# A change to a kernel

A Trainium2 kernel in raw Bass for eight cores. Each change is traced through the code before it is run; then its result is given, and at the end why.

## The inputs

The reference program's inputs, by name, type and shape, before any split over the cores:

~~~text
x: float32 [64, 128, 256]
ctx_1024: float32 [64, 128, 256]
mask_BxSxS2_ik1: int32 [64, 128, 128]
L0_attn_W_attn: float32 [256, 768]
L0_attn_b_attn: float32 [768]
L0_attn_W_proj: float32 [256, 256]
L0_attn_b_proj: float32 [256]
L0_attn_bias_table: float32 [32, 16]
L0_xattn_Wq: float32 [256, 256]
L0_xattn_Wk: float32 [256, 256]
L0_xattn_Wv: float32 [256, 256]
L0_xattn_Wo: float32 [256, 256]
L0_ffn_w_gate: float32 [704, 256]
L0_ffn_w_up: float32 [704, 256]
L0_ffn_w_down: float32 [256, 704]
~~~

## The kernel

This version passes the check below. Parts that the changes do not touch are left out, as marked.

~~~python
from contextlib import ExitStack
import numpy as np
import concourse.bass as bass
from concourse import mybir
F32 = mybir.dt.float32
F16 = mybir.dt.float16
BF16 = mybir.dt.bfloat16
I32 = mybir.dt.int32
ALU = mybir.AluOpType
ACT = mybir.ActivationFunctionType
AX_X = mybir.AxisListType.X
CORES = 8
P = 128
D = 256
KT = D // P
H = 16
DH = D // H
HB = 4
NB = H // HB
FF = 704
NCH = 4
CW = FF // NCH
FT = -(-FF // P)
FTAIL = FF - (FT - 1) * P
BLK = 16
VW = DH + 1
BUCKETS = 32
EPS = 1e-5
TINY = 1e-12
WS = 2.0 ** 6
MASKED = -float(2 ** 30)
FUTURE = -60000.0
SLOTS = 2 * NB
BEHIND = 2
PRODUCTS = ((0, 0), (0, 1), (1, 0))
STAGES = "LABCDE"
SKEW = {s: n for n, s in enumerate(STAGES)}
OF = {"L": "A", "A": "A", "B": "B"}
WORK = [("B", "k"), ("B", "yT"), ("B", "q"), ("C", "attT"), ("L", "xnT"), ("C", "proj"), ("B", "v"), ("E", "hT0"),
        ("E", "hT1"), ("L", "q"), ("L", "k"), ("B", "mT"), ("E", "down"), ("A", "ctxT"), ("A", "attT"), ("A", "proj"),
        ("L", "v"), ("L", "mT"), ("C", "xqT")]
UNITS = [("A", p) for p in range(NB)] + [("B", p) for p in range(NB)]
MAXIMA = [("B", p) for p in range(NB)] + [("L", p) for p in range(NB)]
GATE, UP, TAILS, DOWN = range(4)
FULL = FT - 1
BATCH_ROWS = {GATE: P, UP: P, TAILS: FTAIL, DOWN: P}
BATCH_COLS = {GATE: FULL * D, UP: FULL * D, TAILS: 2 * D, DOWN: KT * FF}
PIECES = [(GATE, 0), (GATE, 2), (UP, 0), (UP, 2), (UP, 4), (TAILS, 0), (DOWN, 0), (DOWN, 2), (DOWN, 4)]
QUANT_SLOTS = {GATE: (1, 1), UP: (1, 7), TAILS: (2, 5), DOWN: (3, 0)}
ROUND_SLOTS = {GATE: [(1, 2), (1, 4), (1, 6)], UP: [(2, 0), (2, 2), (2, 4)], TAILS: [(2, 5), (2, 6), (2, 7)],
               DOWN: [(3, 0), (3, 2), (3, 4)]}
PIECE_SLOTS = [(1, 7), (2, 0), (2, 5), (2, 6), (2, 7), (3, 1), (3, 5), (3, 6), (3, 7)]
def self_bias_buckets():
    d = np.arange(P)
    exact = BUCKETS // 2
    far = exact + (np.log(np.maximum(d, 1).astype(np.float32) / np.float32(exact)) / np.float32(np.log(128 / exact))
                   * np.float32(BUCKETS - exact)).astype(np.int32)
    bucket = np.where(d < exact, d, np.minimum(far, BUCKETS - 1))
    return (np.arange(BUCKETS)[:, None] == bucket[None, :]).astype(np.float32)
def decoder_layer(nc, x, ctx, mask, wqk_a, wv_a, wp_a, bqk_a, bv_a, bp_a, table, wqk_b, wv_b, wp_b,
                  w_gate, w_up, w_down, c_ident, c_bucket, c_parity, c_row, out):
    N = x.shape[0]
    STEPS = N + len(STAGES) - 1
    toeplitz = nc.dram_tensor("toeplitz", [P, H, P], F32, kind="Internal").ap()
    def active(t):
        return "".join(s for s in STAGES if 0 <= t - SKEW[s] < N)
    def before(uses, t, use):
        done = sum(1 for u in uses[:uses.index(use)] if u[0] in active(t))
        return sum(1 for k in range(t) for u in uses if u[0] in active(k)) + done
    with ExitStack() as stack:
        def sb(name, shape, dt=F32):
            return stack.enter_context(nc.sbuf_tensor(name, shape, dt))
        def pb(name):
            return stack.enter_context(nc.psum_tensor(name, [P, 512], F32))
        sems = {}
        def sem(name):
            if name not in sems:
                sems[name] = stack.enter_context(nc.semaphore(name))
            return sems[name]
        ident = sb("ident", [P, P])
        ident16 = sb("ident16", [P, P], F16)
        identb = sb("identb", [P, P], BF16)
        parity = sb("parity", [P, 2])
# ... lines 84 to 95 left out
        bqk = sb("bqk", [P, 2 * D], F16)
        minus16 = sb("minus16", [P, P], F16)
        bvc = sb("bvc", [P, KT])
        bvb = sb("bvb", [P, KT, P])
        bprow = sb("bprow", [1, D])
        bp = sb("bp", [P, D])
        table_sb = sb("table_sb", [BUCKETS, H])
        bucket_sb = sb("bucket_sb", [BUCKETS, P])
        toep = sb("toep", [H, 2 * P])
        bias32 = sb("bias32", [P, H * P])
        biasT_hi = sb("biasT_hi", [P, H, P], F16)
        biasT_lo = sb("biasT_lo", [P, H, P], F16)
        bias_q = sb("bias_q", [P, H, P], BF16)
        mlp = {b: sb(f"mlp{b}", [BATCH_ROWS[b], BATCH_COLS[b]]) for b in (GATE, UP, TAILS, DOWN)}
        wc = bias32[:, 0:KT * FF]
        wamax = sb("wamax", [P, KT * FF // BLK])
        wscale = sb("wscale", [P, KT * FF // BLK])
        winv = sb("winv", [P, KT * FF // BLK])
        wgu = sb("wgu", [P, 2, KT, 2, FF], F16)
        wd = sb("wd", [P, 2, FT, D], F16)
        xt = sb("xt", [P, N, D])
# ... lines 117 to 125 left out
        seen = sb("seen", [P, N])
# ... lines 127 to 160 left out
        hqT = sb("hqT", [P, 2, FT, P], F16)
        work = [pb("work0"), pb("work1")]
        score = [pb("score0"), pb("score1")]
        scoreT = [pb("scoreT0"), pb("scoreT1")]
        pv = pb("pv")
        gu = pb("gu")
        def gu_bank(b, c):
            return pv if b == N - 1 and c % 2 else gu
        def work_of(use):
            return WORK.index(use) % 2
        def work_used(t, use):
            return before([u for u in WORK if work_of(u) == work_of(use)], t, use)
        def units_before(t, s, p):
            return before(UNITS, t, (s, p))
        def maxima_before(t, s, p):
            return before(MAXIMA, t, (s, p))
        def pv_used(t, s):
            return before(["A", "B"], t, s)
        ATTENTION_WEIGHTS = (("A", "qk", wqk_a), ("A", "v", wv_a), ("A", "p", wp_a),
                             ("B", "qk", wqk_b), ("B", "v", wv_b), ("B", "p", wp_b))
        def as_f32(a):
            return a.bitcast(F32)
# ... lines 183 to 204 left out
        def pieces_at(t, u):
            return [n for n in range(len(PIECES)) if PIECE_SLOTS[n] == (t, u)]
        def batches_at(t, u):
            return [b for b in (GATE, UP, TAILS, DOWN) if QUANT_SLOTS[b] == (t, u)]
        block = stack.enter_context(nc.Block())
        @block.sync
        def _(sp):
            sp.dma_start(xt[:, 0, :], x[0]).then_inc(sem("x0_in"), 16)
            for dst, src in ((ident, c_ident), (table_sb, table), (bucket_sb, c_bucket)):
                sp.dma_start(dst[:], src).then_inc(sem("table_in"), 16)
            def load_weight(n):
                s, w, src = ATTENTION_WEIGHTS[n]
                sp.dma_start(raw[s, w][:, :, :], src.rearrange("(k p) n -> p k n", p=P)).then_inc(sem(f"in_{w}_{s}"), 16)
            load_weight(0)
            for dst, src in ((parity, c_parity), (rowf, c_row), (bprow, bp_a)):
                sp.dma_start(dst[:], src).then_inc(sem("consts_in"), 16)
            sp.wait_ge(sem("bqk_clear"), 1)
            for r in (0, DH):
                sp.dma_start(bqk_raw[r:r + 1, :], bqk_a.rearrange("(o n) -> o n", o=1)).then_inc(sem("consts_in"), 16)
            sp.dma_start(bvc[:, :], bv_a.rearrange("(c p) -> p c", p=P), allow_slow_non_contiguous=True)\
                .then_inc(sem("consts_in"), 16)
            sp.wait_ge(sem("toep_ready"), 1)
            rows = bass.AP(toep[:, :].tensor, P, [[2 * P, H], [-1, P], [1, P]])
            sp.dma_start(toeplitz.rearrange("s h t -> h s t"), rows).then_inc(sem("toep_out"), 16)
            load_weight(1)
            load_weight(2)
            sp.wait_ge(sem("toep_out"), 16)
            sp.dma_start(bias32[:, :], toeplitz.rearrange("s h t -> s (h t)")).then_inc(sem("bias_in"), 16)
            sp.dma_start(xt[:, 1:N, :], x[1:N].rearrange("b p d -> p b d")).then_inc(sem("x_in"), 16)
            for b, src in ((GATE, w_gate), (UP, w_up)):
                sp.dma_start(mlp[b][:, :].rearrange("p (r d) -> p r d", d=D),
                             src[0:FULL * P].rearrange("(r p) d -> p r d", p=P)).then_inc(sem(f"mlp_in{b}"), 16)
            sp.dma_start(ctxt[:, :, :], ctx.rearrange("b p d -> p b d")).then_inc(sem("ctx_in"), 16)
            sp.dma_start(maskt[:, :, :], mask.rearrange("b p s -> p b s")).then_inc(sem("mask_in"), 16)
            load_weight(3)
            for a, src in enumerate((w_gate, w_up)):
                sp.dma_start(mlp[TAILS][:, a * D:(a + 1) * D], src[FULL * P:FF]).then_inc(sem(f"mlp_in{TAILS}"), 16)
            sp.dma_start(mlp[DOWN][:, :].rearrange("p (m f) -> p m f", m=KT),
                         w_down.rearrange("(m p) f -> p m f", p=P)).then_inc(sem(f"mlp_in{DOWN}"), 16)
            load_weight(4)
            load_weight(5)
            for t in range(STEPS):
                if "E" in active(t):
                    b = t - SKEW["E"]
                    sp.wait_ge(sem(f"work{work_of(('E', 'down'))}_free"), work_used(t, ("E", "down")) + 1)
                    sp.dma_start(out[b], outt[:, b % 2, :]).then_inc(sem(f"stored{b % 2}"), 16)
            for n in range(2):
                sp.wait_ge(sem(f"stored{n}"), 16 * ((N + 1 - n) // 2))
        @block.gpsimd
        def _(pool):
            nc.gpsimd.memset(bqk_raw[:, :], 0.0).then_inc(sem("bqk_clear"), 1)
            nc.gpsimd.memset(minus16[:, :], -1.0).then_inc(sem("pool_consts"), 1)
            nc.gpsimd.memset(toep[:, :], FUTURE).then_inc(sem("toep_clear"), 1)
            nc.gpsimd.memset(minus_half[:, :], -0.5).then_inc(sem("pool_consts"), 1)
            nc.gpsimd.memset(minus_one[:, :], -1.0).then_inc(sem("pool_consts"), 1)
            nc.gpsimd.memset(eps[:, :], EPS).then_inc(sem("pool_consts"), 1)
            nc.gpsimd.memset(ones1[:, :], 1.0).then_inc(sem("pool_consts"), 1)
            for s in "AB":
                nc.gpsimd.memset(vaug[s][:, :, :, :], 0.0).then_inc(sem("vaug_clear"), 1)
                nc.gpsimd.memset(negmax[s][:, :, :], 0.0).then_inc(sem("pool_consts"), 1)
            pool.wait_ge(sem("vaug_clear"), 2)
            for s in "AB":
                nc.gpsimd.memset(vaug[s][:, 0, :, DH:VW], 1.0).then_inc(sem("pool_consts"), 1)
            pool.wait_ge(sem("pool_consts"), 9)
            def rsqrt_of_variance(s, b):
                pool.wait_ge(sem(f"{s}_mv"), b + 1)
                nc.gpsimd.tensor_tensor(veps[s][:, :], mv[s][:, 1:2], eps[:, :], ALU.add).then_inc(sem(f"{s}_veps"), 1)
                if s != "C":
                    nc.gpsimd.tensor_tensor(nmean[s][:, :], mv[s][:, 0:1], minus_one[:, :], ALU.mult)\
                        .then_inc(sem(f"{s}_nmean"), 1)
                pool.wait_ge(sem(f"{s}_veps"), b + 1)
                nc.gpsimd.tensor_tensor(rstd[s][:, :], veps[s][:, :], minus_half[:, :], ALU.pow)\
                    .then_inc(sem(f"{s}_rstd"), 1)
# ... lines 278 to 280 left out
                if s == "A":
                    pool.wait_ge(sem("A_rstd"), b + 1)
                    pool.wait_ge(sem("seen"), 1)
                    nc.gpsimd.tensor_tensor(rseen[:, :], rstd["A"][:, :], seen[:, b:b + 1], ALU.mult).then_inc(sem("A_rseen"), 1)
                    scale, ready = rseen, "A_rseen"
                pool.wait_ge(sem(ready), b + 1)
                pool.wait_ge(sem(f"{s}_nmean"), b + 1)
                nc.gpsimd.tensor_tensor(nmr[s][:, :], nmean[s][:, :], scale[:, :], ALU.mult).then_inc(sem(f"{s}_nmr"), 1)
            def add_projection_bias(b):
                pool.wait_ge(sem("L_xn"), b + 1)
                pool.wait_ge(sem("bp_ready"), 1)
                nc.gpsimd.tensor_tensor(xt[:, b, :], xt[:, b, :], bp[:, :], ALU.add).then_inc(sem("L_xbias"), 1)
# ... lines 293 to 306 left out
            def round_batch(b, part):
                round_units("wq", b, mlp[b][:, :], wc[0:BATCH_ROWS[b], 0:BATCH_COLS[b]], mlp[b][:, :], wscale, part)
            def weight_remainder(n):
                s, w, _ = ATTENTION_WEIGHTS[n]
                pool.wait_ge(sem("w_hi"), n + 1)
                nc.gpsimd.tensor_scalar(raw[s, w][:, :, :], raw[s, w][:, :, :], WS, None, ALU.mult).then_inc(sem("w_scaled"), 1)
                pool.wait_ge(sem("w_scaled"), n - 2)
                nc.gpsimd.tensor_tensor(split[s, w][:, 1, :, :], raw[s, w][:, :, :], split[s, w][:, 0, :, :],
                                        ALU.subtract).then_inc(sem(f"split_{s}"), 1)
            def probabilities_lo(t, s, p):
                k, u = units_before(t, s, p), UNITS.index((s, p))
                pool.wait_ge(sem("probs"), k + 1)
                if k >= 4:
                    pool.wait_ge(sem("pv_done"), k - 3)
                nc.gpsimd.tensor_tensor(probs_lo[:, u % 4, :], probs[:, u % 2, :], probs_hi[:, u % 4, :],
                                        ALU.subtract).then_inc(sem("probs_lo"), 1)
            def round_x(b, part):
                round_units("xq", b, xqy[:, :], xc[:, :], xq[:, :], xscale, part)
            def round_h(b, part):
                round_units("hq", b, hh[b % 2], hc, hq, hscale, part)
# ... lines 327 to 350 left out
                    if t == 1 and u in (0, 1):
                        weight_remainder(3 + u)
                    if t == 1 and u == 4:
                        weight_remainder(5)
        @block.scalar
        def _(act):
            act.wait_ge(sem("table_in"), 16 * 3)
            nc.scalar.activation(ident16[:, :], ident[:, :], ACT.Copy).then_inc(sem("act_consts"), 1)
            nc.scalar.activation(identb[:, :], ident[:, :], ACT.Copy).then_inc(sem("act_consts"), 1)
            def weight_leading(n):
                s, w, _ = ATTENTION_WEIGHTS[n]
                act.wait_ge(sem(f"in_{w}_{s}"), 16)
                nc.scalar.activation(split[s, w][:, 0, :, :], raw[s, w][:, :, :], ACT.Copy, scale=WS).then_inc(sem("w_hi"), 1)
            def normalise(s, b, dst, src):
                scale = rstd["L"] if s == "L" else rseen
                act.wait_ge(sem(f"{s}_nmr"), b + 1)
                nc.scalar.activation(dst, src, ACT.Identity, bias=nmr[s][:, 0:1], scale=scale[:, 0:1])\
                    .then_inc(sem(f"{s}_xn"), 1)
            def take_piece(n):
                act.wait_ge(sem("wT_up"), n + 1)
                for bank, dst in pieces_of(n)[1]:
                    last = nc.scalar.activation(dst(0), bank, ACT.Copy, scale=WS)
                last.then_inc(sem("wT_hi"), 1)
            def take(t, use, dst, scale=1.0):
                n = work_of(use)
                act.wait_ge(sem(f"work{n}_full"), work_used(t, use) + 1)
                nc.scalar.activation(dst.rearrange("p k t -> p (k t)"), work[n][:, 0:dst.shape[1] * P], ACT.Copy, scale=scale)\
                    .then_inc(sem("%s_%s_hi" % use), 1)
            def take_q(t, s):
                n = work_of((s, "q"))
                act.wait_ge(sem(f"work{n}_full"), work_used(t, (s, "q")) + 1)
                act.wait_ge(sem("qscale"), 1)
                for e in range(2):
                    nc.scalar.activation(qm[OF[s]][:, e, 0].rearrange("p c t -> p (c t)"), work[n][:, 0:2 * P], ACT.Copy,
                                         scale=qscale[:, e:e + 1]).then_inc(sem(f"{s}_q_hi"), 1)
            def take_v(t, s):
                n = work_of((s, "v"))
                act.wait_ge(sem(f"work{n}_full"), work_used(t, (s, "v")) + 1)
                nc.scalar.activation(vaug[OF[s]][:, 0, :, 0:DH], work[n][:, 0:D].rearrange("p (h w) -> p h w", w=DH),
                                     ACT.Copy, scale=1.0 / WS).then_inc(sem(f"{s}_v_hi"), 1)
            def take_mT(t, s):
                n = work_of((s, "mT"))
                act.wait_ge(sem(f"work{n}_full"), work_used(t, (s, "mT")) + 1)
                nc.scalar.activation(mT[OF[s]][:, :], work[n][:, 0:P // 2].bitcast(BF16), ACT.Copy)\
                    .then_inc(sem(f"work{n}_free"), 1)
            def tanh_chunk(b, c):
                n = NCH * b + c
                act.wait_ge(sem("gu_full"), n + 1)
                if n >= 2:
                    act.wait_ge(sem("gu_free"), n - 1)
                nc.scalar.activation(th[:, c % 2, :], gu_bank(b, c)[:, 0:CW], ACT.Tanh, scale=0.5 / WS).then_inc(sem("C_th"), 1)
            def exps(t, s, p):
                k, u = units_before(t, s, p), UNITS.index((s, p))
                act.wait_ge(sem("scoreT_full"), k + 1)
                if k >= 4:
                    act.wait_ge(sem("pv_done"), k - 3)
                nc.scalar.activation(probs_hi[:, u % 4, :], scoreT[u % 2][:, :], ACT.Exp).then_inc(sem("probs_hi"), 1)
                if k >= 2:
                    act.wait_ge(sem("probs_lo"), k - 1)
                nc.scalar.activation(probs[:, u % 2, :], scoreT[u % 2][:, :], ACT.Exp).then_inc(sem("probs"), 1)
            weight_leading(0)
            act.wait_ge(sem("consts_in"), 16 * 6)
            nc.scalar.activation(row[:, :, :], rowf[:, :, :], ACT.Copy).then_inc(sem("act_consts"), 1)
            for n in (1, 2):
                weight_leading(n)
            for t in range(STEPS):
                now = active(t)
                for u in range(SLOTS):
# ... lines 419 to 467 left out
        def _(dve):
            def by_block(a, width):
                return a[:, 0:width].rearrange("p (n k) -> p n k", k=BLK)
            def spread(a, rows, width):
                return a[0:rows, 0:width // BLK].unsqueeze(2).to_broadcast([rows, width // BLK, BLK])
            def to_units(name, n, v, amax, scale, inv, factor):
                rows, width = v.shape
                blocks = width // BLK
                nc.vector.tensor_reduce(amax[0:rows, 0:blocks], by_block(v, width), AX_X, ALU.max,
                                        apply_absolute_value=True).then_inc(sem(f"{name}_amax"), 1)
                dve.wait_ge(sem(f"{name}_amax"), n + 1)
                nc.vector.tensor_scalar(scale[0:rows, 0:blocks], amax[0:rows, 0:blocks], 1.0 / 6.0, factor * TINY,
                                        ALU.mult, ALU.max).then_inc(sem(f"{name}_scale"), 1)
                dve.wait_ge(sem(f"{name}_scale"), n + 1)
                nc.vector.reciprocal(inv[0:rows, 0:blocks], scale[0:rows, 0:blocks]).then_inc(sem(f"{name}_inv"), 1)
                dve.wait_ge(sem(f"{name}_inv"), n + 1)
                nc.vector.scalar_tensor_tensor(by_block(v, width), by_block(v, width), 1.0 - 2.0 ** -23,
                                               spread(inv, rows, width), ALU.mult, ALU.mult).then_inc(sem(f"{name}_y"), 1)
            def round_constant(name, n, v, c):
                dve.wait_ge(sem(f"{name}_y"), n + 1)
                nc.vector.tensor_scalar(c.bitcast(I32), v.bitcast(I32), 0x7F800000, None, ALU.bitwise_and)\
                    .then_inc(sem(f"{name}_exp"), 1)
                dve.wait_ge(sem(f"{name}_exp"), n + 1)
                nc.vector.tensor_scalar(c, c, 1.0, 1.5 * 2 ** 22, ALU.max, ALU.mult).then_inc(sem(f"{name}_c"), 1)
            def quantise_batch(b):
                rows, cols = BATCH_ROWS[b], BATCH_COLS[b]
                dve.wait_ge(sem(f"mlp_in{b}"), 32 if b == TAILS else 16)
                if b == GATE:
                    dve.wait_ge(sem("bias_lo"), 1)
                else:
                    dve.wait_ge(sem("wq_done"), b)
                to_units("wq", b, mlp[b][:, :], wamax, wscale, winv, 1.0)
                round_constant("wq", b, mlp[b][:, :], wc[0:rows, 0:cols])
            def piece_remainders(n):
                dve.wait_ge(sem("wT_hi"), n + 1)
                for bank, dst in pieces_of(n)[1]:
                    last = nc.vector.scalar_tensor_tensor(dst(1), bank, WS, dst(0), ALU.mult, ALU.subtract)
                last.then_inc(sem("wT_copied"), 1)
            def weight_remainder(n):
                s, w, _ = ATTENTION_WEIGHTS[n]
                dve.wait_ge(sem("w_hi"), n + 1)
                nc.vector.scalar_tensor_tensor(split[s, w][:, 1, :, :], raw[s, w][:, :, :], WS, split[s, w][:, 0, :, :],
                                               ALU.mult, ALU.subtract).then_inc(sem(f"split_{s}"), 1)
            def moments(s, b, src):
                nc.vector.bn_stats(stats[s][:, :], src).then_inc(sem(f"{s}_stats"), 1)
                dve.wait_ge(sem(f"{s}_stats"), b + 1)
                nc.vector.bn_aggr(mv[s][:, :], stats[s][:, :]).then_inc(sem(f"{s}_mv"), 1)
            def rest(t, use, hl, scale=1.0):
                n = work_of(use)
                dve.wait_ge(sem("%s_%s_hi" % use), t - SKEW[use[0]] + 1)
                hi, lo = hl(0), hl(1)
                nc.vector.scalar_tensor_tensor(lo.rearrange("p k t -> p (k t)"), work[n][:, 0:lo.shape[1] * P], scale,
                                               hi.rearrange("p k t -> p (k t)"), ALU.mult, ALU.subtract)\
                    .then_inc(sem(f"work{n}_free"), 1)
            def rest_v(t, s):
                n = work_of((s, "v"))
                dve.wait_ge(sem(f"{s}_v_hi"), t - SKEW[s] + 1)
                nc.vector.scalar_tensor_tensor(vaug[OF[s]][:, 1, :, 0:DH], work[n][:, 0:D].rearrange("p (h w) -> p h w", w=DH),
                                               1.0 / WS, vaug[OF[s]][:, 0, :, 0:DH], ALU.mult, ALU.subtract)\
                    .then_inc(sem(f"work{n}_free"), 1)
            def rest_q(t, s):
                n = work_of((s, "q"))
                dve.wait_ge(sem("qscale"), 1)
                dve.wait_ge(sem(f"{s}_q_hi"), 2 * (t - SKEW[s] + 1))
                for e in range(2):
                    last = nc.vector.scalar_tensor_tensor(qm[OF[s]][:, e, 1].rearrange("p c t -> p (c t)"), work[n][:, 0:2 * P],
                                                          qscale[:, e:e + 1], qm[OF[s]][:, e, 0].rearrange("p c t -> p (c t)"),
                                                          ALU.mult, ALU.subtract)
                last.then_inc(sem(f"work{n}_free"), 1)
            def gated(b, c):
                n = NCH * b + c
                dve.wait_ge(sem("C_th"), n + 1)
                nc.vector.scalar_tensor_tensor(th[:, c % 2, :], th[:, c % 2, :], 1.0, gu_bank(b, c)[:, 0:CW], ALU.add, ALU.mult)\
                    .then_inc(sem("C_hg"), 1)
                dve.wait_ge(sem("C_hg"), n + 1)
                nc.vector.scalar_tensor_tensor(hh[b % 2][:, c * CW:(c + 1) * CW], th[:, c % 2, :], WS ** -2,
                                               gu_bank(b, c)[:, CW:2 * CW], ALU.mult, ALU.mult).then_inc(sem("gu_free"), 1)
            def maximum(t, s, p):
                k = maxima_before(t, s, p)
                dve.wait_ge(sem("score_full"), k + 1)
                nc.vector.tensor_reduce(negmax[OF[s]][:, p, 0:HB], score[p % 2][:, :].rearrange("p (h t) -> p h t", h=HB),
                                        AX_X, ALU.max, negate=True).then_inc(sem("score_free"), 1)
            def divide_by_sum(t, s):
                dve.wait_ge(sem("pv_done"), NB * (pv_used(t, s) + 1))
                heads = pv[:, 0:H * VW].rearrange("p (h w) -> p h w", w=VW)
                nc.vector.reciprocal(rsum[s][:, :], heads[:, :, DH]).then_inc(sem(f"{s}_rsum"), 1)
                dve.wait_ge(sem(f"{s}_rsum"), t - SKEW[s] + 1)
                nc.vector.tensor_tensor(att[s][:, :].rearrange("p (h w) -> p h w", w=DH), heads[:, :, 0:DH],
                                        rsum[s][:, :].unsqueeze(2).to_broadcast([P, H, DH]), ALU.mult)\
                    .then_inc(sem("pv_free"), 1)
            def prepare_masks():
                maskf = maskt[:, :, :].bitcast(F32)
                dve.wait_ge(sem("mask_in"), 16)
                nc.vector.tensor_scalar(maskf, maskt[:, :, :], 0.0, None, ALU.not_equal).then_inc(sem("mask_read"), 1)
                dve.wait_ge(sem("mask_read"), 1)
                nc.vector.tensor_reduce(seen[:, :], maskf, AX_X, ALU.max).then_inc(sem("seen"), 1)
                dve.wait_ge(sem("seen"), 1)
                nc.vector.tensor_scalar(seenm[:, :], seen[:, :], -MASKED, None, ALU.mult).then_inc(sem("seenm"), 1)
                dve.wait_ge(sem("seenm"), 1)
                nc.vector.scalar_tensor_tensor(maskb, maskf, -1.0, seenm[:, :].unsqueeze(2).to_broadcast([P, N, P]),
                                               ALU.add, ALU.mult).then_inc(sem("maskb"), 1)
            def add_to_residual(t, use, dst, residual):
                n = work_of(use)
                dve.wait_ge(sem(f"work{n}_full"), work_used(t, use) + 1)
                nc.vector.scalar_tensor_tensor(dst, work[n][:, 0:D], 1.0 / WS, residual, ALU.mult, ALU.add)\
                    .then_inc(sem(f"work{n}_free"), 1)
                dve.wait_ge(sem(f"work{n}_free"), work_used(t, use) + 1)
            def quantise_x(b):
                dve.wait_ge(sem("C_rstd"), b + 1)
                nc.vector.tensor_scalar(xqy[:, :], x2[:, b % 3, :], mv["C"][:, 0:1], rstd["C"][:, 0:1],
                                        ALU.subtract, ALU.mult).then_inc(sem("C_xn"), 1)
                dve.wait_ge(sem("C_xn"), b + 1)
                to_units("xq", b, xqy[:, :], xamax, xscale, xinv, 1.0)
                round_constant("xq", b, xqy[:, :], xc[:, :])
            def h_to_units(b):
                dve.wait_ge(sem("gu_free"), NCH * (b + 1))
                to_units("hq", b, hh[b % 2], hamax, hscale, hinv, 2.0)
            def h_constant(b):
                round_constant("hq", b, hh[b % 2], hc)
            def round_last_h():
                b = N - 1
                dve.wait_ge(sem("hq_c"), N)
                nc.vector.tensor_tensor(hh[b % 2], hh[b % 2], hc, ALU.add).then_inc(sem("hq_up"), 1)
                dve.wait_ge(sem("hq_up"), N)
                nc.vector.tensor_tensor(hh[b % 2], hh[b % 2], hc, ALU.subtract).then_inc(sem("hq_round"), 1)
                dve.wait_ge(sem("hq_round"), N)
                nc.vector.tensor_tensor(by_block(hq, FF), by_block(hh[b % 2], FF), spread(hscale, P, FF), ALU.mult)\
                    .then_inc(sem("hq_done"), 1)
            def store_output(t):
                b = t - SKEW["E"]
                n = work_of(("E", "down"))
                dve.wait_ge(sem(f"work{n}_full"), work_used(t, ("E", "down")) + 1)
                if b >= 2:
                    dve.wait_ge(sem(f"stored{b % 2}"), 16 * (b // 2))
                nc.vector.scalar_tensor_tensor(outt[:, b % 2, :], work[n][:, 0:D], 0.5 / WS, x2[:, b % 3, :],
                                               ALU.mult, ALU.add).then_inc(sem(f"work{n}_free"), 1)
            dve.wait_ge(sem("toep_up"), 1)
            dve.wait_ge(sem("toep_clear"), 1)
            nc.vector.tensor_copy(toep[:, P:2 * P], pv[0:H, 0:P]).then_inc(sem("toep_ready"), 1)
            dve.wait_ge(sem("x0_in"), 16)
            moments("L", 0, xt[:, 0, :])
            weight_remainder(0)
            dve.wait_ge(sem("consts_in"), 16 * 6)
            for k in range(KT):
                nc.vector.tensor_scalar(bvb[:, k, :], ident[:, :], 0.0, bvc[:, k:k + 1], ALU.mult, ALU.add)\
                    .then_inc(sem("bvb"), 1)
            nc.vector.tensor_scalar(qscale[:, :], parity[:, :], 1.0 / WS, None, ALU.mult).then_inc(sem("qscale"), 1)
            nc.vector.tensor_scalar(bqk_raw[:, :], bqk_raw[:, :], -WS, None, ALU.mult).then_inc(sem("bqk_scaled"), 1)
            dve.wait_ge(sem("bqk_scaled"), 1)
            nc.vector.tensor_scalar(bqk_hi[:, :], bqk_raw[:, :], -1.0, None, ALU.mult).then_inc(sem("bqk_hi"), 1)
            dve.wait_ge(sem("bqk_hi"), 1)
            nc.vector.scalar_tensor_tensor(bqk[:, :], bqk_hi[:, :], ident[:, DH:DH + 1], bqk_raw[:, :], ALU.mult, ALU.add)                .then_inc(sem("bqk_ready"), 1)
            for n in (1, 2):
                weight_remainder(n)
            bias_hi = biasT_hi[:, :, :].rearrange("p h t -> p (h t)")
            for t in range(STEPS):
                now = active(t)
                for u in range(SLOTS):
                    if t == 1 and u == 0:
                        prepare_masks()
                    if u == 0:
# ... lines 629 to 660 left out
                        if "E" in now:
                            rest(t, ("E", "hT0"), lambda x: hqT[:, x, 0:4, :])
                            rest(t, ("E", "hT1"), lambda x: hqT[:, x, 4:FT, :])
                        if "D" in now:
                            gated(t - 4, 3)
                    if t == 0 and u == 3:
                        dve.wait_ge(sem("bias_in"), 16)
                        nc.vector.tensor_copy(bias_hi, bias32[:, :]).then_inc(sem("bias_hi"), 1)
                        dve.wait_ge(sem("bp_up"), 1)
                        nc.vector.tensor_copy(bp[:, :], gu[:, 0:D]).then_inc(sem("bp_ready"), 1)
                    if u == 4:
                        if "L" in now:
                            rest_q(t, "L")
                            rest(t, ("L", "k"), lambda x: khl["A"][:, x], 1.0 / WS)
                        if "C" in now:
                            quantise_x(t - 3)
                    if t == 0 and u == 4:
                        dve.wait_ge(sem("bias_hi"), 1)
                        nc.vector.tensor_tensor(biasT_lo[:, :, :].rearrange("p h t -> p (h t)"), bias32[:, :], bias_hi,
                                                ALU.subtract).then_inc(sem("bias_lo"), 1)
                    if u == 5:
                        if "A" in now:
                            divide_by_sum(t, "A")
                        if "E" in now:
                            store_output(t)
                        if "L" in now:
# ... lines 687 to 719 left out
        def _(pe):
            def opened(t, use):
                n, used = work_of(use), work_used(t, use)
                if used:
                    pe.wait_ge(sem(f"work{n}_free"), used)
                return work[n], sem(f"work{n}_full")
            def taken(t, use):
                pe.wait_ge(sem(f"work{work_of(use)}_free"), work_used(t, use) + 1)
            def transpose_rows(t, use, src):
                bank, full = opened(t, use)
                for k in range(KT):
                    last = nc.tensor.transpose(bank[:, k * P:(k + 1) * P], src[:, k * P:(k + 1) * P], ident[:, :])
                last.then_inc(full, 1)
            def feature_major(t, s, what, w0, src):
                bank, full = opened(t, (s, what))
                for c in range(2):
                    cols = slice(w0 + c * P, w0 + (c + 1) * P)
                    if s == "L":
                        nc.tensor.matmul(bank[:, c * P:(c + 1) * P], bqk[:, cols], minus16[:, :], start=True, stop=False)
                    for k in range(KT):
                        for wx, sx in PRODUCTS:
                            last = nc.tensor.matmul(bank[:, c * P:(c + 1) * P], split[OF[s], "qk"][:, wx, k, cols],
                                                    src[:, sx, k, :], start=(s != "L" and k == 0 and wx + sx == 0),
                                                    stop=(k == KT - 1 and (wx, sx) == PRODUCTS[-1]))
                last.then_inc(full, 1)
            def token_major(t, use, w, src):
                bank, full = opened(t, use)
                for k in range(KT):
                    for wx, sx in PRODUCTS:
                        last = nc.tensor.matmul(bank[:, 0:D], src[:, sx, k, :], w[:, wx, k, :],
                                                start=(k == 0 and wx + sx == 0),
                                                stop=(k == KT - 1 and (wx, sx) == PRODUCTS[-1]))
                last.then_inc(full, 1)
            def maximum_scores(t, s, p):
                k = maxima_before(t, s, p)
# ... lines 755 to 762 left out
                for h in range(HB):
                    c, e = h // 2, h % 2
                    last = nc.tensor.matmul(bank[:, h * P:(h + 1) * P], qm[OF[s]][rows, e, 0, c, :], khl[OF[s]][rows, 0, c, :],
                                            start=False, stop=(h == HB - 1))
                last.then_inc(sem("score_full"), 1)
            def transposed_scores(t, s, p):
                k, u = units_before(t, s, p), UNITS.index((s, p))
                if k >= 2:
                    pe.wait_ge(sem("probs"), k - 1)
                bank = scoreT[u % 2]
                if s == "A":
                    nc.tensor.matmul(bank[:, :], ident16[:, :], biasT_hi[:, HB * p:HB * (p + 1), :], start=True, stop=False)
                    nc.tensor.matmul(bank[:, :], ident16[:, :], biasT_lo[:, HB * p:HB * (p + 1), :], start=False, stop=False)
                else:
                    nc.tensor.matmul(bank[:, :].rearrange("p (h t) -> p h t", h=HB), maskb[:, t - SKEW["B"], :],
                                     identb[:, :].unsqueeze(1).to_broadcast([P, HB, P]), start=True, stop=False)
                rows = slice(32 * p, 32 * p + 32)
                for h in range(HB):
                    nc.tensor.matmul(bank[:, h * P:(h + 1) * P], row[rows, h, :], mT[s][rows, :], start=False, stop=False)
                for c in range(2):
                    for kp, qp in PRODUCTS:
                        last = nc.tensor.matmul(bank[:, 2 * c * P:2 * (c + 1) * P], khl[s][rows, kp, c, :],
                                                qm[s][rows, :, qp, c, :], start=False,
                                                stop=(c == 1 and (kp, qp) == PRODUCTS[-1]))
                last.then_inc(sem("scoreT_full"), 1)
            def probs_times_v(t, s, p):
                u = UNITS.index((s, p))
# ... lines 790 to 792 left out
                for h in range(HB):
                    head = HB * p + h
                    for px, vx in PRODUCTS:
                        pr = (probs_hi, probs_lo)[px]
                        last = nc.tensor.matmul(pv[:, head * VW:(head + 1) * VW], pr[:, u % 4, h * P:(h + 1) * P],
                                                vaug[s][:, vx, head, :], start=(px + vx == 0),
                                                stop=((px, vx) == PRODUCTS[-1]))
                last.then_inc(sem("pv_done"), 1)
            def transpose_maxima(t, s):
                bank, full = opened(t, (s, "mT"))
                pe.wait_ge(sem("score_free"), maxima_before(t, s, NB - 1) + 1)
                nc.tensor.transpose(bank[:, 0:P // 2].bitcast(BF16), negmax[OF[s]][:, :, :].rearrange("p a b -> p (a b)"),
                                    identb[:, :]).then_inc(full, 1)
            def gate_up(b, c):
                n = NCH * b + c
                last_one = n - 1 if b == N - 1 and c else n
                if last_one > 0:
                    pe.wait_ge(sem("gu_free"), last_one)
                bank = gu_bank(b, c)
                for k in range(KT):
                    for wx, sx in PRODUCTS:
                        last = nc.tensor.matmul(bank[:, 0:2 * CW].rearrange("p (a f) -> p a f", a=2), xqT[:, sx, k, :],
                                                wgu[:, wx, k, :, c * CW:(c + 1) * CW], start=(k == 0 and wx + sx == 0),
                                                stop=(k == KT - 1 and (wx, sx) == PRODUCTS[-1]))
                last.then_inc(sem("gu_full"), 1)
            def transpose_h(t, g, tiles):
                bank, full = opened(t, ("E", f"hT{g}"))
                for m, k in enumerate(tiles):
                    w = min(P, FF - k * P)
                    last = nc.tensor.transpose(bank[0:w, m * P:(m + 1) * P], hq[:, k * P:k * P + w], ident[:, :])
                last.then_inc(full, 1)
            def down(t):
                bank, full = opened(t, ("E", "down"))
                for k in range(FT):
                    w = min(P, FF - k * P)
                    for wx, sx in PRODUCTS:
                        last = nc.tensor.matmul(bank[:, 0:D], hqT[0:w, sx, k, :], wd[0:w, wx, k, :],
                                                start=(k == 0 and wx + sx == 0),
                                                stop=(k == FT - 1 and (wx, sx) == PRODUCTS[-1]))
                last.then_inc(full, 1)
            def transpose_piece(n):
                pe.wait_ge(sem("wq_done"), PIECES[n][0] + 1)
                if n:
                    pe.wait_ge(sem("wT_copied"), n)
                else:
                    pe.wait_ge(sem("bp_ready"), 1)
                for src, dst in pieces_of(n)[0]:
                    rows = src.shape[0]
                    last = nc.tensor.transpose(dst, src, ident[0:rows, 0:rows])
                last.then_inc(sem("wT_up"), 1)
            pe.wait_ge(sem("table_in"), 16 * 3)
            nc.tensor.matmul(pv[0:H, 0:P], table_sb[:, :], bucket_sb[:, :], start=True, stop=True)\
                .then_inc(sem("toep_up"), 1)
            pe.wait_ge(sem("act_consts"), 3)
            pe.wait_ge(sem("pool_consts"), 9)
            for t in range(STEPS):
                now = active(t)
                for u in range(SLOTS):
                    if u == 0:
                        if "A" in now:
                            taken(t - 1, ("L", "mT"))
                            transposed_scores(t, "A", 0)
# ... lines 855 to 861 left out
                        if "D" in now:
                            if t == SKEW["D"]:
                                pe.wait_ge(sem("wT_copied"), len(PIECES))
                            taken(t - 1, ("C", "xqT"))
                            gate_up(t - 4, 0)
# ... lines 867 to 938 left out
                        if "A" in now:
                            probs_times_v(t, "A", 3)
                        if "B" in now:
                            taken(t, ("B", "mT"))
                            transposed_scores(t, "B", 0)
                    if t == 0 and u == 4:
                        pe.wait_ge(sem("bias_hi"), 1)
                        for c in range(NB):
                            if c >= 2:
                                pe.wait_ge(sem("biasq"), c - 1)
                            for h in range(HB):
                                last = nc.tensor.transpose(score[c % 2][:, h * P // 2:(h + 1) * P // 2].bitcast(F16),
                                                           biasT_hi[:, HB * c + h, :], ident16[:, :])
                            last.then_inc(sem("biasq_up"), 1)
                        pe.wait_ge(sem("biasq"), NB)
                    if u == 5:
                        if "B" in now:
                            transposed_scores(t, "B", 1)
                        if "E" in now:
# ... lines 958 to 999 left out
SPLIT = ("x", "ctx", "mask")
def by_row_tile(w):
    n = np.arange(H)
    slot = (n % HB // 2) * (H // 2) + 2 * (n // HB) + n % 2
    order = np.argsort(slot)
    return np.ascontiguousarray(w.reshape(w.shape[:-1] + (H, DH))[..., order, :].reshape(w.shape))
def kernel(**inputs):
# ... lines 1007 to 1031 left out
    args = [nc.dram_tensor(k, v.shape, mybir.dt.from_np(v.dtype), kind="ExternalInput").ap()
            for k, v in per_core[0].items()]
    out = nc.dram_tensor("out", per_core[0]["x"].shape, F32, kind="ExternalOutput").ap()
# ... lines 1035 to 1038 left out
~~~

## The check

Each version is built for the chip and then run in the instruction-level simulator with its race detector on. The run must end, and the outputs must be finite and agree with the reference within bounds. A version can fail by a data race, a semaphore race, a deadlock, NaN or inf, wrong values, a read of memory that it has not written, or a refusal by the build. The simulator fills memory that was never written with NaN and refuses most reads of bytes that still belong to an earlier tile.

## Change 1, to the kernel above

~~~diff
--- before.py
+++ after.py
@@ -30,6 +30,8 @@
 WS = 2.0 ** 6
 MASKED = -float(2 ** 30)
 FUTURE = -60000.0
+BIAS_ROWS = (0, P // 2)
+BIAS_TOKENS = 512 // (2 * H)
 SLOTS = 2 * NB
 BEHIND = 2
 PRODUCTS = ((0, 0), (0, 1), (1, 0))
@@ -61,7 +63,6 @@
                   w_gate, w_up, w_down, c_ident, c_bucket, c_parity, c_row, out):
     N = x.shape[0]
     STEPS = N + len(STAGES) - 1
-    toeplitz = nc.dram_tensor("toeplitz", [P, H, P], F32, kind="Internal").ap()
     def active(t):
         return "".join(s for s in STAGES if 0 <= t - SKEW[s] < N)
     def before(uses, t, use):
@@ -99,15 +100,14 @@
         bvb = sb("bvb", [P, KT, P])
         bprow = sb("bprow", [1, D])
         bp = sb("bp", [P, D])
-        table_sb = sb("table_sb", [BUCKETS, H])
-        bucket_sb = sb("bucket_sb", [BUCKETS, P])
-        toep = sb("toep", [H, 2 * P])
-        bias32 = sb("bias32", [P, H * P])
-        biasT_hi = sb("biasT_hi", [P, H, P], F16)
-        biasT_lo = sb("biasT_lo", [P, H, P], F16)
+        table_sb = sb("table_sb", [P, H])
+        bucket_sb = sb("bucket_sb", [P, P])
+        table16 = sb("table16", [P, 2, H], F16)
+        distance = sb("distance", [P, 2 * P], F16)
+        biasT = sb("biasT", [P, 2, H, P], F16)
         bias_q = sb("bias_q", [P, H, P], BF16)
         mlp = {b: sb(f"mlp{b}", [BATCH_ROWS[b], BATCH_COLS[b]]) for b in (GATE, UP, TAILS, DOWN)}
-        wc = bias32[:, 0:KT * FF]
+        wc = sb("wc", [P, KT * FF])
         wamax = sb("wamax", [P, KT * FF // BLK])
         wscale = sb("wscale", [P, KT * FF // BLK])
         winv = sb("winv", [P, KT * FF // BLK])
@@ -164,6 +164,9 @@
         scoreT = [pb("scoreT0"), pb("scoreT1")]
         pv = pb("pv")
         gu = pb("gu")
+        BIAS_BANK = [work[0], work[1], score[0], score[1], scoreT[0], scoreT[1], pv, gu]
+        def bias_columns(b):
+            return biasT[:, :, :, b * BIAS_TOKENS:(b + 1) * BIAS_TOKENS].rearrange("p x h t -> p (x h) t")
         def gu_bank(b, c):
             return pv if b == N - 1 and c % 2 else gu
         def work_of(use):
@@ -210,8 +213,10 @@
         @block.sync
         def _(sp):
             sp.dma_start(xt[:, 0, :], x[0]).then_inc(sem("x0_in"), 16)
-            for dst, src in ((ident, c_ident), (table_sb, table), (bucket_sb, c_bucket)):
-                sp.dma_start(dst[:], src).then_inc(sem("table_in"), 16)
+            for r in BIAS_ROWS:
+                sp.dma_start(table_sb[r:r + BUCKETS, :], table).then_inc(sem("table_in"), 16)
+                sp.dma_start(bucket_sb[r:r + BUCKETS, :], c_bucket).then_inc(sem("table_in"), 16)
+            sp.dma_start(ident[:, :], c_ident).then_inc(sem("ident_in"), 16)
             def load_weight(n):
                 s, w, src = ATTENTION_WEIGHTS[n]
                 sp.dma_start(raw[s, w][:, :, :], src.rearrange("(k p) n -> p k n", p=P)).then_inc(sem(f"in_{w}_{s}"), 16)
@@ -223,13 +228,8 @@
                 sp.dma_start(bqk_raw[r:r + 1, :], bqk_a.rearrange("(o n) -> o n", o=1)).then_inc(sem("consts_in"), 16)
             sp.dma_start(bvc[:, :], bv_a.rearrange("(c p) -> p c", p=P), allow_slow_non_contiguous=True)\
                 .then_inc(sem("consts_in"), 16)
-            sp.wait_ge(sem("toep_ready"), 1)
-            rows = bass.AP(toep[:, :].tensor, P, [[2 * P, H], [-1, P], [1, P]])
-            sp.dma_start(toeplitz.rearrange("s h t -> h s t"), rows).then_inc(sem("toep_out"), 16)
             load_weight(1)
             load_weight(2)
-            sp.wait_ge(sem("toep_out"), 16)
-            sp.dma_start(bias32[:, :], toeplitz.rearrange("s h t -> s (h t)")).then_inc(sem("bias_in"), 16)
             sp.dma_start(xt[:, 1:N, :], x[1:N].rearrange("b p d -> p b d")).then_inc(sem("x_in"), 16)
             for b, src in ((GATE, w_gate), (UP, w_up)):
                 sp.dma_start(mlp[b][:, :].rearrange("p (r d) -> p r d", d=D),
@@ -252,9 +252,10 @@
                 sp.wait_ge(sem(f"stored{n}"), 16 * ((N + 1 - n) // 2))
         @block.gpsimd
         def _(pool):
+            nc.gpsimd.memset(distance[:, :], 0.0).then_inc(sem("distance_clear"), 1)
+            nc.gpsimd.memset(table16[:, :, :], 0.0).then_inc(sem("distance_clear"), 1)
             nc.gpsimd.memset(bqk_raw[:, :], 0.0).then_inc(sem("bqk_clear"), 1)
             nc.gpsimd.memset(minus16[:, :], -1.0).then_inc(sem("pool_consts"), 1)
-            nc.gpsimd.memset(toep[:, :], FUTURE).then_inc(sem("toep_clear"), 1)
             nc.gpsimd.memset(minus_half[:, :], -0.5).then_inc(sem("pool_consts"), 1)
             nc.gpsimd.memset(minus_one[:, :], -1.0).then_inc(sem("pool_consts"), 1)
             nc.gpsimd.memset(eps[:, :], EPS).then_inc(sem("pool_consts"), 1)
@@ -354,9 +355,14 @@
                         weight_remainder(5)
         @block.scalar
         def _(act):
-            act.wait_ge(sem("table_in"), 16 * 3)
+            act.wait_ge(sem("ident_in"), 16)
             nc.scalar.activation(ident16[:, :], ident[:, :], ACT.Copy).then_inc(sem("act_consts"), 1)
             nc.scalar.activation(identb[:, :], ident[:, :], ACT.Copy).then_inc(sem("act_consts"), 1)
+            def take_bias(parity):
+                for b in range(parity, len(BIAS_BANK), 2):
+                    act.wait_ge(sem("bias_up"), b + 1)
+                    nc.scalar.activation(bias_columns(b), BIAS_BANK[b][:, :].rearrange("p (t y) -> p y t", y=2 * H), ACT.Copy)\
+                        .then_inc(sem("bias_act"), 1)
             def weight_leading(n):
                 s, w, _ = ATTENTION_WEIGHTS[n]
                 act.wait_ge(sem(f"in_{w}_{s}"), 16)
@@ -409,6 +415,7 @@
                     act.wait_ge(sem("probs_lo"), k - 1)
                 nc.scalar.activation(probs[:, u % 2, :], scoreT[u % 2][:, :], ACT.Exp).then_inc(sem("probs"), 1)
             weight_leading(0)
+            take_bias(0)
             act.wait_ge(sem("consts_in"), 16 * 6)
             nc.scalar.activation(row[:, :, :], rowf[:, :, :], ACT.Copy).then_inc(sem("act_consts"), 1)
             for n in (1, 2):
@@ -492,9 +499,7 @@
             def quantise_batch(b):
                 rows, cols = BATCH_ROWS[b], BATCH_COLS[b]
                 dve.wait_ge(sem(f"mlp_in{b}"), 32 if b == TAILS else 16)
-                if b == GATE:
-                    dve.wait_ge(sem("bias_lo"), 1)
-                else:
+                if b != GATE:
                     dve.wait_ge(sem("wq_done"), b)
                 to_units("wq", b, mlp[b][:, :], wamax, wscale, winv, 1.0)
                 round_constant("wq", b, mlp[b][:, :], wc[0:rows, 0:cols])
@@ -601,11 +606,24 @@
                     dve.wait_ge(sem(f"stored{b % 2}"), 16 * (b // 2))
                 nc.vector.scalar_tensor_tensor(outt[:, b % 2, :], work[n][:, 0:D], 0.5 / WS, x2[:, b % 3, :],
                                                ALU.mult, ALU.add).then_inc(sem(f"work{n}_free"), 1)
-            dve.wait_ge(sem("toep_up"), 1)
-            dve.wait_ge(sem("toep_clear"), 1)
-            nc.vector.tensor_copy(toep[:, P:2 * P], pv[0:H, 0:P]).then_inc(sem("toep_ready"), 1)
+            dve.wait_ge(sem("distance_clear"), 2)
+            for r in BIAS_ROWS:
+                nc.vector.memset(distance[r + BUCKETS:r + BUCKETS + 1, P:2 * P], 1.0).then_inc(sem("future_row"), 1)
+                nc.vector.memset(table16[r + BUCKETS:r + BUCKETS + 1, 0, :], FUTURE).then_inc(sem("future_row"), 1)
+            dve.wait_ge(sem("table_in"), 16 * 4)
+            for n, r in enumerate(BIAS_ROWS):
+                rows = slice(r, r + BUCKETS)
+                nc.vector.tensor_copy(table16[rows, 0, :], table_sb[rows, :]).then_inc(sem("table_hi"), 1)
+                nc.vector.tensor_copy(distance[rows, 0:P], bucket_sb[rows, ::-1]).then_inc(sem("distance"), 1)
+                dve.wait_ge(sem("table_hi"), n + 1)
+                nc.vector.tensor_tensor(table16[rows, 1, :], table_sb[rows, :], table16[rows, 0, :], ALU.subtract)\
+                    .then_inc(sem("distance"), 1)
             dve.wait_ge(sem("x0_in"), 16)
             moments("L", 0, xt[:, 0, :])
+            for b in range(1, len(BIAS_BANK), 2):
+                dve.wait_ge(sem("bias_up"), b + 1)
+                nc.vector.tensor_copy(bias_columns(b), BIAS_BANK[b][:, :].rearrange("p (t y) -> p y t", y=2 * H))\
+                    .then_inc(sem("bias_dve"), 1)
             weight_remainder(0)
             dve.wait_ge(sem("consts_in"), 16 * 6)
             for k in range(KT):
@@ -619,7 +637,6 @@
             nc.vector.scalar_tensor_tensor(bqk[:, :], bqk_hi[:, :], ident[:, DH:DH + 1], bqk_raw[:, :], ALU.mult, ALU.add)                .then_inc(sem("bqk_ready"), 1)
             for n in (1, 2):
                 weight_remainder(n)
-            bias_hi = biasT_hi[:, :, :].rearrange("p h t -> p (h t)")
             for t in range(STEPS):
                 now = active(t)
                 for u in range(SLOTS):
@@ -664,8 +681,6 @@
                         if "D" in now:
                             gated(t - 4, 3)
                     if t == 0 and u == 3:
-                        dve.wait_ge(sem("bias_in"), 16)
-                        nc.vector.tensor_copy(bias_hi, bias32[:, :]).then_inc(sem("bias_hi"), 1)
                         dve.wait_ge(sem("bp_up"), 1)
                         nc.vector.tensor_copy(bp[:, :], gu[:, 0:D]).then_inc(sem("bp_ready"), 1)
                     if u == 4:
@@ -674,10 +689,6 @@
                             rest(t, ("L", "k"), lambda x: khl["A"][:, x], 1.0 / WS)
                         if "C" in now:
                             quantise_x(t - 3)
-                    if t == 0 and u == 4:
-                        dve.wait_ge(sem("bias_hi"), 1)
-                        nc.vector.tensor_tensor(biasT_lo[:, :, :].rearrange("p h t -> p (h t)"), bias32[:, :], bias_hi,
-                                                ALU.subtract).then_inc(sem("bias_lo"), 1)
                     if u == 5:
                         if "A" in now:
                             divide_by_sum(t, "A")
@@ -771,8 +782,8 @@
                     pe.wait_ge(sem("probs"), k - 1)
                 bank = scoreT[u % 2]
                 if s == "A":
-                    nc.tensor.matmul(bank[:, :], ident16[:, :], biasT_hi[:, HB * p:HB * (p + 1), :], start=True, stop=False)
-                    nc.tensor.matmul(bank[:, :], ident16[:, :], biasT_lo[:, HB * p:HB * (p + 1), :], start=False, stop=False)
+                    nc.tensor.matmul(bank[:, :], ident16[:, :], biasT[:, 0, HB * p:HB * (p + 1), :], start=True, stop=False)
+                    nc.tensor.matmul(bank[:, :], ident16[:, :], biasT[:, 1, HB * p:HB * (p + 1), :], start=False, stop=False)
                 else:
                     nc.tensor.matmul(bank[:, :].rearrange("p (h t) -> p h t", h=HB), maskb[:, t - SKEW["B"], :],
                                      identb[:, :].unsqueeze(1).to_broadcast([P, HB, P]), start=True, stop=False)
@@ -840,11 +851,22 @@
                     rows = src.shape[0]
                     last = nc.tensor.transpose(dst, src, ident[0:rows, 0:rows])
                 last.then_inc(sem("wT_up"), 1)
-            pe.wait_ge(sem("table_in"), 16 * 3)
-            nc.tensor.matmul(pv[0:H, 0:P], table_sb[:, :], bucket_sb[:, :], start=True, stop=True)\
-                .then_inc(sem("toep_up"), 1)
+            pe.wait_ge(sem("distance"), 2 * len(BIAS_ROWS))
+            pe.wait_ge(sem("future_row"), 2 * len(BIAS_ROWS))
+            for j in range(0, len(BIAS_BANK), 2):
+                for i in range(BIAS_TOKENS):
+                    for n, r in enumerate(BIAS_ROWS):
+                        token = (j + n) * BIAS_TOKENS + i
+                        rows = slice(r, r + P // 2)
+                        last = nc.tensor.matmul(BIAS_BANK[j + n][:, i * 2 * H:(i + 1) * 2 * H],
+                                                distance[rows, P - 1 - token:2 * P - 1 - token],
+                                                table16[rows, :, :].rearrange("k x h -> k (x h)"), start=True, stop=True)
+                        if i == BIAS_TOKENS - 1:
+                            last.then_inc(sem("bias_up"), 1)
             pe.wait_ge(sem("act_consts"), 3)
             pe.wait_ge(sem("pool_consts"), 9)
+            pe.wait_ge(sem("bias_act"), len(BIAS_BANK) // 2)
+            pe.wait_ge(sem("bias_dve"), len(BIAS_BANK) // 2)
             for t in range(STEPS):
                 now = active(t)
                 for u in range(SLOTS):
@@ -942,13 +964,12 @@
                             taken(t, ("B", "mT"))
                             transposed_scores(t, "B", 0)
                     if t == 0 and u == 4:
-                        pe.wait_ge(sem("bias_hi"), 1)
                         for c in range(NB):
                             if c >= 2:
                                 pe.wait_ge(sem("biasq"), c - 1)
                             for h in range(HB):
                                 last = nc.tensor.transpose(score[c % 2][:, h * P // 2:(h + 1) * P // 2].bitcast(F16),
-                                                           biasT_hi[:, HB * c + h, :], ident16[:, :])
+                                                           biasT[:, 0, HB * c + h, :], ident16[:, :])
                             last.then_inc(sem("biasq_up"), 1)
                         pe.wait_ge(sem("biasq"), NB)
                     if u == 5:
~~~

### Trace

1. Diff walk.
- Constants: `BIAS_ROWS` = (0, 64), `BIAS_TOKENS` = 512 // 32 = 16.
- The DRAM scratch `toeplitz` goes.
- SBUF: `toep`, `bias32`, `biasT_hi` and `biasT_lo` go. `table_sb` and `bucket_sb` grow to 128 partitions. `table16`, `distance`, `biasT` and a separate `wc` arrive.
- `BIAS_BANK` names all eight PSUM banks; `bias_columns(b)` is a 16-token slice.
- SP: four `table_in` DMAs, a new `ident_in`; the toep round trip and `bias_in` go.
- Pool: two clears on `distance_clear`; `toep_clear` goes.
- ACT: waits `ident_in`; `take_bias(0)` drains even banks.
- DVE: builds the operands and drains odd banks; `bias_hi` and `bias_lo` work goes; GATE loses its `bias_lo` wait.
- PE: 128 matmuls, waits on `bias_act` and `bias_dve`; readers use `biasT[:, 0/1]`.

2. Space. Removed per partition: 1024 (`toep`) + 8192 (`bias32`) + 8192 (hi and lo). Added: 8192 (`biasT`) + 5632 (`wc`) + 64 + 512. The total falls by 3008 bytes.

3. Is every byte that PE reads written? The operands are `distance[rows, P - 1 - token:2 * P - 1 - token]` and `table16[rows, :, :]`, with rows 0:64 or 64:128. Pool clears both tensors whole. DVE waits `distance_clear` for 2, which is all its increments, then memsets partitions 32 and 96. The copies fill 0:32 and 64:96. Partitions 33..63 and 97..127 stay zero, so no NaN enters the sum. DVE's memsets and copies cover disjoint bytes.

4. Table loads. Four DMAs give 64, and DVE waits `16 * 4`. Only the full count passes, so shared-semaphore partial increments cannot mislead it. The DMAs fill partitions 0:32 and 64:96 of `table_sb` and `bucket_sb`; DVE reads just those rows.

5. DVE read-after-write. The subtract reads `table16[rows, 0, :]`, written by the first copy of the same trip. The Trainium skill's VectorE page says the pipeline drain does not make that safe. Trip n=0 waits `table_hi` for 1, n=1 waits for 2: the wait closes it. Its two SBUF inputs both begin at partition 0, or both at 64, so the differing-quadrant hazard does not arise.

6. Does PE see all of it? `distance` gets one increment from each reversed copy and one from each subtract: 4, equal to `2 * len(BIAS_ROWS)`. The high-part copy is ordered before the subtract through `table_hi`. `future_row` gets 4 and PE waits 4. Covered.

7. Values. `distance[k, m]` = bucket[k, 127 - m] for m below 128. Token 0 takes columns 127..254: output partition 0 reads distance 0, and partitions 1..127 read m = 128..254, the future row. Token 50 takes 77..204: partition 0 has m = 77, distance 50; partition 50 has distance 0; partition 51 has the future row. Token 127 takes 0..127, distances 127..0. The old `rows` pattern gave `toep[h, P + t - s]`, distance t - s with key s on the partition and FUTURE below zero. The layouts agree. -60000 is a multiple of 32 and exact in fp16; the future row's low half stays zero.

8. Precision. Each sum has one nonzero product: a one-hot 1.0 times an fp16 value. The fp32 PSUM result converts back to fp16 exactly. High and low parts match the old split of the fp32 bias.

9. Columns. Token i of a bank occupies `i * 32:(i + 1) * 32`; i = 15 ends at 512, so each bank is full. The drain reads `"p (t y) -> p y t"`, [128, 32, 16]. The destination merges x (step 2048) and h (step 128) into 32 items of step 128, followed by 16 tokens. Shapes match. Bank 3 holds tokens 48..63 on both sides.

10. `start=True` on every matmul clears the bank's written bits. Could it damage earlier tokens? Only bits are cleared, not data, and no group accumulates over several matmuls. Each column is written once.

11. Row tiles and bank conflicts. K=64 at partition 0 and K=64 at partition 64 may overlap in the array. The skill's PSUM page makes it an error when two row tiles of one tiling mode write one bank and quadrant at the same time. Here `BIAS_BANK[j + n]` sends n=0 to banks 0, 2, 4, 6 and n=1 to 1, 3, 5, 7. No bank gets both tiles.

12. Semaphore meaning. At i = 15 the increments come in order bank j, bank j+1. The TensorE page states that matmuls complete in program order, so `bias_up` at b + 1 means bank b is done. ACT waits 1, 3, 5, 7; DVE waits 2, 4, 6, 8. ACT on bank 0 while PE fills bank 2 touches a different bank; ACT and DVE never share one.

13. Bank reuse. PE waits `bias_act` 4 and `bias_dve` 4 before the `for t` loop. That protects every bank from the first real use and orders all `biasT` reads, including the transposes at t=0, u=4, which lost `bias_hi`.

14. Who now guards `ident`? PE first reads it after `act_consts` 3, posted after ACT waits `ident_in`. DVE reads it in `bvb`; before that `weight_remainder(0)` waits `w_hi` 1, posted by ACT's `weight_leading(0)`, itself after `ident_in`. The chain holds. The `bqk_ready` computation comes later still.

15. Lost waits. `toep_clear` served only `toep`; `bqk_raw` is still guarded by `bqk_clear` and `consts_in` 96. GATE's `bias_lo` wait protected `bias32` beneath `wc`; `wc` is now separate, and `quantise_batch(GATE)` still waits `mlp_in0`. Later batches keep `wq_done`.

16. Cycles? DVE needs Pool clears and DMAs, then PE needs DVE. ACT needs `in_qk_A` and then `bias_up`. PE's bias loop needs nothing from ACT or from the drains. SP waits only `bqk_clear` before its remaining loads. No cycle. `pool_consts` still counts 5 + 2 + 2 = 9, since the removed memset used another name.

17. Legality. The one-partition memsets start at 32 and 96. GpSimd touches no PSUM. The drains write fp16 to SBUF, not PSUM. Matmul operands are both fp16, with odd-element starts allowed by the 2-byte alignment rule, and output is one fp32 bank slice. `bucket_sb[rows, ::-1]` yields step -1; the VectorE page lists step ±1 among its modes, so the instruction is plausible. The Trainium skill does not say how the builder's slicing handles a negative step; this stays a small open risk.

18. The left-out lines, including those of maximum_scores and the consumer of `biasq_up`, might mention a removed name; they are not guessed at.

19. Weighing. No fault was found in values, ordering or space. The riskiest new access is the pair of row tiles writing PSUM together, closed by `BIAS_BANK[j + n]`, with reuse closed by `pe.wait_ge(sem("bias_dve"), len(BIAS_BANK) // 2)` and its ACT twin. The remaining doubt is the reversed slice at build. The forecast is that the version should pass.

Verdict before the run: it passes the check (chance of passing: 85 in 100).

### Result

The version passed the check. It also gave the right result on a Trainium2 chip.

## Why change 1 passed

A near version failed with a data race:

~~~text
RaceCondition: Serialization hazard (Pool instruction with Q7 core 0 writing SBUF partitions 32-47 then Pool instruction with Q7 core 2 writing SBUF partitions 32-47): the earlier instruction is Pool instruction #8 and engine Pool is only synchronized with Pool instructions through #6 when the current instruction issues; two Q7 cores both reading, or both writing, the same 16 SBUF partitions at the same time can corrupt data and hang the Pool engine (seen on trn2 hardware). Make the Pool engine wait for the earlier instruction's completion before it issues the current one.
Earlier instruction:
[cut]
~~~

From that version to this one:

~~~diff
--- before.py
+++ after.py
@@ -255,8 +255,4 @@
             nc.gpsimd.memset(distance[:, :], 0.0).then_inc(sem("distance_clear"), 1)
             nc.gpsimd.memset(table16[:, :, :], 0.0).then_inc(sem("distance_clear"), 1)
-            pool.wait_ge(sem("distance_clear"), 2)
-            for r in BIAS_ROWS:
-                nc.gpsimd.memset(distance[r + BUCKETS:r + BUCKETS + 1, P:2 * P], 1.0).then_inc(sem("future_row"), 1)
-                nc.gpsimd.memset(table16[r + BUCKETS:r + BUCKETS + 1, 0, :], FUTURE).then_inc(sem("future_row"), 1)
             nc.gpsimd.memset(bqk_raw[:, :], 0.0).then_inc(sem("bqk_clear"), 1)
             nc.gpsimd.memset(minus16[:, :], -1.0).then_inc(sem("pool_consts"), 1)
@@ -611,6 +607,9 @@
                 nc.vector.scalar_tensor_tensor(outt[:, b % 2, :], work[n][:, 0:D], 0.5 / WS, x2[:, b % 3, :],
                                                ALU.mult, ALU.add).then_inc(sem(f"work{n}_free"), 1)
+            dve.wait_ge(sem("distance_clear"), 2)
+            for r in BIAS_ROWS:
+                nc.vector.memset(distance[r + BUCKETS:r + BUCKETS + 1, P:2 * P], 1.0).then_inc(sem("future_row"), 1)
+                nc.vector.memset(table16[r + BUCKETS:r + BUCKETS + 1, 0, :], FUTURE).then_inc(sem("future_row"), 1)
             dve.wait_ge(sem("table_in"), 16 * 4)
-            dve.wait_ge(sem("distance_clear"), 2)
             for n, r in enumerate(BIAS_ROWS):
                 rows = slice(r, r + BUCKETS)
~~~

The future row sits at partitions 32 and 96, between the table rows and zeros, so something must write single partitions after the full clears. The line that keeps this right is `nc.vector.memset(distance[r + BUCKETS:r + BUCKETS + 1, P:2 * P], 1.0)` with its `table16` twin: they run on the Vector engine, which has no Q7 cores, behind `dve.wait_ge(sem("distance_clear"), 2)`. PE waits for all four `future_row` counts.

The near version issued these four memsets from Pool. There the cores are counted from the operand's start partition, so core 0 writes partition 32. A full-height memset starting at partition 0 gives partitions 32-47 to core 2. The message names exactly that pair of cores. The earlier one is an r = 0 memset, likely the `table16` one. The later is likely `bqk_raw` or `minus16`, since the message is cut and the shape of `bqk_raw` is left out. The near version's wait on `distance_clear` covered only the two clears, and nothing waited on `future_row` before the next Pool memset. The rule comes from the message and goes by partitions, so different buffers do not help.

In the passing version every Pool memset printed starts at partition 0, so each core keeps its own partitions.

The trace in hindsight. The forecast was right. Steps 3, 6 and 13 carry it: clears before rows, four `distance` and four `future_row` counts before PE, and both drains before reuse. Recounted, the space change is 17408 bytes removed and 14400 added, 3008 less, as stated. Step 17 noted that the memsets "start at 32 and 96" but asked only about operand legality; that issuing them from Pool would race was not seen, and this is the gap. Step 17's doubt about `bucket_sb[rows, ::-1]` was a guess; the build, simulator and chip accepted it. Step 18 rested on left-out lines; the result shows that none of them broke the version.

To carry over. When a change adds small memsets at a non-zero start partition, check which engine issues them: on Pool the Q7 cores are counted from that start, so a neighbouring full-height Pool write with no completion wait between can put two cores on the same 16 partitions even in different buffers.
